# A change to a kernel

A Trainium2 kernel in raw Bass. Each change is traced through the code before it is run; then its result is given, and at the end why.

## The inputs

From the reference program:

~~~python
kernel_name = 'mk_cond_seq_d2_seqx_r4_045e4b'
~~~

The reference program's inputs, by name, type and shape:

~~~text
x: float32 [32, 256, 256]
cond_256: float32 [32, 64]
L0_cond_norm_w: float32 [256, 64]
L0_cond_up_w: float32 [2048, 256]
L0_cond_down_w: float32 [256, 1024]
L1_cond_Wd: float32 [128, 256]
L1_cond_bd: float32 [128]
L1_cond_Wu: float32 [256, 128]
L1_cond_bu: float32 [256]
L1_cond_Wdd: float32 [32768, 64]
L1_cond_bdd: float32 [32768]
L1_cond_Wdu: float32 [32768, 64]
L1_cond_bdu: float32 [32768]
~~~

## The kernel

This version passes the check below. Parts that the changes do not touch are left out, as marked.

~~~python
from contextlib import ExitStack
import concourse.bass as bass
from concourse import mybir
F32 = mybir.dt.float32
F16 = mybir.dt.float16
BF16 = mybir.dt.bfloat16
I32 = mybir.dt.int32
ALU = mybir.AluOpType
ACT = mybir.ActivationFunctionType
AX = mybir.AxisListType
P = 128
B, S, D = 32, 256, 256
C = 64
FF = 1024
BN = 128
TPB = S // P
NT = B * TPB
KD = D // P
JF = FF // P
NC = FF // 512
DELTA_SCALE = 0.1
RMS_EPS = 1e-6
QUANT_EPS = 1e-5
QMAX = 127.0
ROUND = 1.5 * 2.0 ** 23
RSQRT_GUESS = float(0x5F3759DF)
GCH = 16
BCH = 8
CHUNK = GCH * P
NGC = P // GCH
NBK = P // BCH
NGEN = 2 * NGC
GENERATED = 2 * NGEN
POOL_COLS = 1152
POOL_PIECES = 4
U_SCALE = 256.0
W_SCALE = 256.0
C_SCALE = 16.0
A_SCALE = 256.0
XT_SLOTS = 2
XN_SLOTS = 4
QT_SLOTS = 3
AM_SLOTS = 8
# ... lines 44 to 46 left out
AD_SLOTS = 3
OUT_SLOTS = 3
N_BASE = 4
N_SMALL = 2
N_NEWTON = 11
IDLE_FIRST = 9
IDLE_SECOND = 4
LAST_T = NT - 1
LAST_B = B - 1
HALF = FF // 2
ACT_COLS = 3 * P
PIECE = HALF // 2
DOWN = 3
FIRST = 4
CHUNK_STEP = [FIRST + 1 + q for q in range(NGEN)]
def adapter_step(b):
    return max(2 * b + 7, CHUNK_STEP[-1] + 4 + (4 * b + 2) // 3)
ADAPT = [adapter_step(b) for b in range(B)]
def adapter_splits(s):
    return [b for b in range(B) if (min(ADAPT[b] - 2, NT - 4 + b - (B - 4)) if b < LAST_B else NT - 2) == s]
def scales(s):
    return [b for b in range(3, B) if 2 * b - 2 == s]
def downs(s, c):
    late = {(4, 1): [0], (5, 0): [1], (5, 1): [2]}
    return late.get((s, c), [s - DOWN] if c == 0 and s - DOWN >= 3 else [])
def residuals(s):
    return {4: [0], 5: [1]}.get(s, [s - DOWN] if s - DOWN >= 3 else [])
def chunk(s, lag):
    return [q for q in range(NGEN) if CHUNK_STEP[q] + lag == s]
def sequences(s, lead):
    return [b for b in range(B) if ADAPT[b] - lead == s]
def outputs(s):
    return sequences(s, -1)
def split_tiles(s):
    return [t for t in range(NT) if max(ADAPT[t // TPB] - 4 + t % TPB, t + DOWN) == s]
def after(engine, semaphore, count):
    if count > 0:
        engine.wait_ge(semaphore, count)
def build(nc, xT, xn, condT, norm_wT, up_wT, down_wT, WdT, bd, WuT, bu, WddT, bddT, WduT, bduT, out):
    with ExitStack() as ctx:
        def sb(name, shape, dt):
            return ctx.enter_context(nc.sbuf_tensor(name, shape, dt))
        def sem(name):
            return ctx.enter_context(nc.semaphore(name))
# ... lines 91 to 96 left out
        cdiag_hi = sb("cdiag_hi", [P, 2, B], F16)
        cdiag_lo = sb("cdiag_lo", [P, 2, B], F16)
        scaleT = sb("scaleT", [P, KD, B], F32)
        stage = sb("stage", [P, 2, CHUNK], F32)
        wsplit = sb("wsplit", [P, 2, 2, CHUNK], F16)
# ... lines 102 to 105 left out
        base = sb("base", [P, 2, 256], F32)
        adapt = sb("adapt", [P, 2, B, 256], F32)
# ... lines 108 to 130 left out
        bias_raw = x1[:, JF + 1:JF + 3]
# ... lines 132 to 145 left out
        bank = [ctx.enter_context(nc.psum_tensor(f"bank{i}", [P, 512], F32)) for i in range(8)]
# ... lines 147 to 150 left out
        gen_ps = [bank[5], bank[6], bank[7]]
# ... lines 152 to 181 left out
        base_ready = sem("base_ready")
        w_scaled = sem("w_scaled")
        w_hi_p = sem("w_hi_p")
        w_hi_v = sem("w_hi_v")
        w_lo_v = sem("w_lo_v")
        w_lo_p = sem("w_lo_p")
        gen_full = sem("gen_full")
        gen_done = sem("gen_done")
        first_xs_hi = sem("first_xs_hi")
        xs_hi_done = sem("xs_hi_done")
# ... lines 192 to 224 left out
        qT_a_done = sem("qT_a_done")
        qT_v_done = sem("qT_v_done")
        late_x1_hi_done = sem("late_x1_hi_done")
        last_x1_hi_done = sem("last_x1_hi_done")
        late_lo_done = sem("late_lo_done")
        x_turned = sem("x_turned")
        x61T_done = sem("x61T_done")
        x62T_done = sem("x62T_done")
        x63T_hi_done = sem("x63T_hi_done")
        x63T_lo_done = sem("x63T_lo_done")
        stored_last = sem("stored_last")
        mid_done = sem("mid_done")
        o_full = sem("o_full")
        outb_done = sem("outb_done")
        out_done = sem("out_done")
        stored = [sem(f"stored{i}") for i in range(OUT_SLOTS)]
        def u_banks(t, c):
            return (second_val[c], second_gate[c]) if t == 1 else (u_val[c], u_gate[c])
        def gel_of(t, c):
            return second_gel[:, c] if t == 1 else gel[:, c]
        def hid_of(t):
            return early_hid[t - 2] if t in (2, 3) else hid[:, t % 2]
        def up_part(part, c, k):
            return part[:, c, k].rearrange("p v f -> p (v f)")
        def slot_count(n, slots):
            return 16 * (n // slots + 1)
        def ad_views(b, w):
            src = adapt[:, w, b, :].rearrange("p (x h m) -> p h x m", h=2, x=NBK)
            hi, lo = (part[:, w].rearrange("p (h x m) -> p h x m", h=2, x=NBK) for part in ad_parts(b))
            return src, hi, lo
        def ad_parts(b):
            if b >= B - 2:
                return late_ad_hi[:, b - B + 2], late_ad_lo[:, b - B + 2]
            return ad_hi[:, b % AD_SLOTS], ad_lo[:, b % AD_SLOTS]
        def mids(b):
            return (late_mid, late_mid_hi, late_mid_lo) if b in (B - 3, LAST_B) else (mid[:], mid_hi[:], mid_lo[:])
        block = ctx.enter_context(nc.Block())
        @block.sync
        def _(sp):
            def load_x(b):
                after(sp, xs_done, b - XT_SLOTS + 1)
                sp.dma_start(xT_s[:, b % XT_SLOTS], xT[b]).then_inc(ld_xT[b % XT_SLOTS], 16)
                after(sp, x1_done, (b - XN_SLOTS + 1) * TPB)
                sp.dma_start(xn_s[:, b % XN_SLOTS], xn[b]).then_inc(ld_xn[b % XN_SLOTS], 16)
            def load_chunk(q):
                after(sp, w_lo_v, q - 1)
                after(sp, w_lo_p, q - 1)
                src, at = (WddT, q) if q < NGC else (WduT, q - NGC)
                sp.dma_start(stage[:, q % 2, :], src[:, at * CHUNK:(at + 1) * CHUNK]).then_inc(ld_stage[q % 2], 16)
            def transpose_q(t):
                sp.wait_ge(qn_done, t + 1)
                after(sp, y_full, t - QT_SLOTS + 1)
                sp.sem_inc(turn)
                sp.dma_start(qT[:, t % QT_SLOTS], qn[:, t % 2], transpose=True).then_inc(qT_done[t % QT_SLOTS], 16)
            def transpose_x1(t):
                if t < LAST_T - 4:
                    sp.wait_ge(x1_lo_done, t + 1)
                else:
                    sp.wait_ge(late_lo_done, t - LAST_T + 5)
                after(sp, mid_full, t // TPB - X1T_SLOTS + 1)
                sp.sem_inc(turn)
                sp.dma_start(x1T[:, t // TPB % X1T_SLOTS, :, t % TPB], x1n[:, t % X1N_SLOTS].rearrange("p h d -> p (h d)"),
                             transpose=True).then_inc(x1T_done[t % X1N_SLOTS], 16)
            def store(b):
                sp.wait_ge(out_done, b + 1)
                sp.dma_start(out[b], out_s[:, b % OUT_SLOTS]).then_inc(stored[b % OUT_SLOTS], 16)
            def store_last_first():
                sp.wait_ge(out_done, B)
                sp.dma_start(out[LAST_B, :, 0], late_out[:, 0]).then_inc(stored_last, 16)
# ... lines 294 to 300 left out
            for i in range(2):
                part = slice(i * JF * D // 2, (i + 1) * JF * D // 2)
                sp.dma_start(raw_down[:, part], down_wT[:, part]).then_inc(ld_down[i], 16)
            load_x(2)
            for i, (w, b) in enumerate(((WdT, bddT), (WuT, bduT))):
                sp.dma_start(base[:, i, :], w).then_inc(ld_base, 16)
                sp.dma_start(bias_raw[:, i], b).then_inc(ld_base, 16)
            load_chunk(0)
            sp.dma_start(bd_col[:], bd).then_inc(ld_small, 16)
            sp.dma_start(bu_row[:], bu.to_broadcast([P, D])).then_inc(ld_small, 16)
            load_chunk(1)
            load_x(3)
            for s in range(NT):
# ... lines 314 to 317 left out
                for b in sequences(s, -2):
                    store(b)
                if s % TPB == 0 and 3 < s // TPB + 2 < B:
                    load_x(s // TPB + 2)
                for q in chunk(s, -2):
# ... lines 323 to 329 left out
            for i in range(OUT_SLOTS):
                sp.wait_ge(stored[i], 16 * len(range(i, B - 2, OUT_SLOTS)))
            sp.wait_ge(stored_last, 16 * (TPB + 1))
        @block.gpsimd
        def _(pool):
            nc.gpsimd.memset(threehalf[:], 1.5).then_inc(const_ready, 1)
            nc.gpsimd.memset(zero[:], 0.0).then_inc(const_ready, 1)
            nc.gpsimd.memset(cdiag_hi[:], 0.0).then_inc(const_ready, 1)
            nc.gpsimd.memset(cdiag_lo[:], 0.0).then_inc(const_ready, 1)
            nc.gpsimd.memset(ones[:], 1.0).then_inc(const_ready, 1)
            def low_part(q):
                pool.wait_ge(w_hi_p, q + 1)
                piece = POOL_COLS // POOL_PIECES
                for i in range(POOL_PIECES):
                    cols = slice(CHUNK - POOL_COLS + i * piece, CHUNK - POOL_COLS + (i + 1) * piece)
                    ins = nc.gpsimd.tensor_tensor(wsplit[:, q % 2, 1, cols], stage[:, q % 2, cols],
                                                  wsplit[:, q % 2, 0, cols], ALU.subtract)
                ins.then_inc(w_lo_p, 1)
            def rsqrt(b):
                nh, y, tmp = nwt[:, 1], nwt[:, 2], nwt[:, 3]
                pool.wait_ge(guess_done, b * 2 + 2)
                for n in range(3):
                    at = (b - 1) * N_NEWTON + 4 * n
                    if n:
                        pool.wait_ge(newton, at)
                    nc.gpsimd.tensor_tensor(tmp, y, y, ALU.mult).then_inc(newton, 1)
                    pool.wait_ge(newton, at + 1)
                    nc.gpsimd.tensor_tensor(tmp, tmp, nh, ALU.mult).then_inc(newton, 1)
                    pool.wait_ge(newton, at + 2)
                    nc.gpsimd.tensor_tensor(tmp, tmp, threehalf[:], ALU.add).then_inc(newton, 1)
                    pool.wait_ge(newton, at + 3)
                    if n < 2:
                        nc.gpsimd.tensor_tensor(y, y, tmp, ALU.mult).then_inc(newton, 1)
                    else:
                        after(pool, hid_done, (b - XN_SLOTS + 1) * TPB * NC)
                        nc.gpsimd.tensor_tensor(rms[:, b % XN_SLOTS], y, tmp, ALU.mult).then_inc(rms_done, 1)
            def dequantization(t):
                if t == 0:
                    pool.wait_ge(tern_ready, 1)
                pool.wait_ge(amax127_done, t + 1)
                a = amax[:, t % AM_SLOTS]
                nc.gpsimd.tensor_tensor(a[:, 3:4], a[:, 1:2], wsum[:, 1:2], ALU.mult).then_inc(deq_done, 1)
            def adapter_low(b):
                pool.wait_ge(ad_hi_done, b * 2 + 2)
                for w in range(2):
                    src, hi, lo = ad_views(b, w)
                    ins = nc.gpsimd.tensor_tensor(lo, src, hi, ALU.subtract)
                ins.then_inc(ad_done, 1)
            def identity():
                pool.wait_ge(const_ready, 5)
                for out_i in (ident, ident_b[:]):
                    nc.gpsimd.affine_select(out_i, ones[:], [[-1, P]], ALU.is_equal, 0.0, base=0, channel_multiplier=1
                                            ).then_inc(ident_ready, 1)
            def residual_low(t):
                if t < LAST_T - 2:
                    pool.wait_ge(x1_hi_done, t + 1)
                else:
                    pool.wait_ge(late_x1_hi_done, t - LAST_T + 3)
                parts = x1n[:, t % X1N_SLOTS]
                nc.gpsimd.tensor_tensor(parts[:, 1], x1[:, t % X1_SLOTS], parts[:, 0], ALU.subtract
                                        ).then_inc(late_lo_done, 1)
            def output_bias_last(i):
                pool.wait_ge(x1_done, LAST_T + i)
                nc.gpsimd.tensor_tensor(late_out[:, i], x1[:, (LAST_T - 1 + i) % X1_SLOTS], bu_row[:], ALU.add
                                        ).then_inc(outb_done, 1)
            def output_bias(b):
                if b == 0:
                    pool.wait_ge(ld_small, 16 * N_SMALL)
                pool.wait_ge(x1_done, b * TPB + TPB)
                after(pool, stored[b % OUT_SLOTS], 16 * (b // OUT_SLOTS))
                for i in range(TPB):
                    nc.gpsimd.tensor_tensor(out_s[:, b % OUT_SLOTS, i], x1[:, (b * TPB + i) % X1_SLOTS], bu_row[:], ALU.add
                                            ).then_inc(outb_done, 1)
            def output_bias_tile(b, i):
                pool.wait_ge(x1_done, b * TPB + i + 1)
                pool.wait_ge(stored[b % OUT_SLOTS], 16 * (b // OUT_SLOTS))
                nc.gpsimd.tensor_tensor(out_s[:, b % OUT_SLOTS, i], x1[:, (b * TPB + i) % X1_SLOTS], bu_row[:], ALU.add
                                        ).then_inc(outb_done, 1)
            def base_sum():
                pool.wait_ge(ld_base, 16 * N_BASE)
                nc.gpsimd.tensor_scalar(bias_raw, bias_raw, DELTA_SCALE, None, ALU.mult).then_inc(base_ready, 1)
                pool.wait_ge(base_ready, 1)
                nc.gpsimd.tensor_tensor(base[:], base[:], bias_raw, ALU.add).then_inc(base_ready, 1)
                pool.wait_ge(base_ready, 2)
                nc.gpsimd.tensor_scalar(base[:], base[:], A_SCALE, None, ALU.mult).then_inc(base_ready, 1)
            def split_cond():
                pool.wait_ge(ld_cond, 16 * 2)
                pool.wait_ge(ld_cond_again, 16)
                nc.gpsimd.tensor_scalar(cond16[:], cond2[:], C_SCALE, None, ALU.mult).then_inc(cond16_ready, 1)
                pool.wait_ge(const_ready, 4)
                pool.wait_ge(cond16_ready, 1)
                for half in range(2):
                    rows = slice(half * C, (half + 1) * C)
                    nc.gpsimd.tensor_scalar(cdiag_hi[rows, half], cond16[rows], 1.0, None, ALU.mult
                                            ).then_inc(cdiag_ready, 1)
                pool.wait_ge(cdiag_ready, 2)
                for half in range(2):
                    rows = slice(half * C, (half + 1) * C)
                    nc.gpsimd.tensor_tensor(cdiag_lo[rows, half], cond16[rows], cdiag_hi[rows, half], ALU.subtract
                                            ).then_inc(cdiag_ready, 1)
                pool.wait_ge(cdiag_ready, 4)
            def middle_low(b):
                pool.wait_ge(relu_done, b * 2 + 2)
                whole, hi, lo = mids(b)
                nc.gpsimd.tensor_tensor(lo, whole, hi, ALU.subtract).then_inc(mid_done, 1)
            split_cond()
            rsqrt(1)
            rsqrt(2)
            for t in range(FIRST - 2):
                dequantization(t)
            for s in range(FIRST, NT):
                for b in sequences(s, -1):
# ... lines 442 to 451 left out
                if s == LAST_T - 1:
                    residual_low(LAST_T - 4)
                for b in adapter_splits(s):
                    adapter_low(b)
                if s == NT - 4:
                    identity()
            output_bias(B - 3)
            dequantization(LAST_T - 1)
            residual_low(LAST_T - 3)
            middle_low(B - 4)
            dequantization(LAST_T)
            residual_low(LAST_T - 2)
            output_bias_tile(B - 2, 1)
            middle_low(B - 3)
            residual_low(LAST_T - 1)
            output_bias_tile(B - 2, 0)
            output_bias_last(0)
            output_bias_last(1)
            middle_low(B - 2)
        @block.scalar
        def _(act):
            def high_part(q):
                act.wait_ge(ld_stage[q % 2], slot_count(q, 2))
                after(act, gen_full, 2 * q - 2)
                first, rest = slice(CHUNK - POOL_COLS, CHUNK), slice(0, CHUNK - POOL_COLS)
                nc.scalar.activation(stage[:, q % 2, first], stage[:, q % 2, first], ACT.Copy, scale=W_SCALE
                                     ).then_inc(w_scaled, 1)
                nc.scalar.activation(wsplit[:, q % 2, 0, rest], stage[:, q % 2, rest], ACT.Copy, scale=W_SCALE
                                     ).then_inc(w_hi_v, 1)
                act.wait_ge(w_scaled, q + 1)
                nc.scalar.copy(wsplit[:, q % 2, 0, first], stage[:, q % 2, first]).then_inc(w_hi_p, 1)
            def scaled_high(b):
                act.wait_ge(scale_ready, 1)
                act.wait_ge(ld_xT[b % XT_SLOTS], slot_count(b, XT_SLOTS))
                after(act, u_full, (b - 1) * TPB * NC)
                for k in range(KD):
                    nc.scalar.activation(xs_hi[:, b % 2, k], xT_s[:, b % XT_SLOTS, k], ACT.Copy,
                                         scale=scaleT[:, k, b:b + 1]).then_inc(xs_hi_done, 1)
            def squares(b):
                after(act, sq_done, b * TPB)
                act.wait_ge(ld_xn[b % XN_SLOTS], slot_count(b, XN_SLOTS))
                after(act, ms_done, b - XN_SLOTS + 1)
                for i in range(TPB):
                    nc.scalar.activation(sq_junk[:, i], xn_s[:, b % XN_SLOTS, i], ACT.Square,
                                         accum_out=ssum[:, b % XN_SLOTS, i:i + 1]).then_inc(sq_done, 1)
            def gelu(t, c):
                if c == 0 and t % TPB == 0:
                    act.wait_ge(rms_done, t // TPB + 1)
                held = 0 if t == 2 else t - 1
                if t != 1:
                    after(act, hid_done, held * NC + c + 1)
                act.wait_ge(u_full, (c * TPB + t if t < TPB else t * NC + c) + 1)
                nc.scalar.activation(gel_of(t, c), u_banks(t, c)[1][:], ACT.Gelu,
                                     scale=rms[:, t // TPB % XN_SLOTS, t % TPB:t % TPB + 1]).then_inc(gelu_done, 1)
            def gelu_piece(i):
                after(act, hid_done, LAST_T * NC)
                act.wait_ge(u_full, LAST_T * NC + 2 + i)
                nc.scalar.activation(gel[:, 1, i * PIECE:(i + 1) * PIECE], piece_gate[i][:, 0:PIECE], ACT.Gelu,
                                     scale=rms[:, LAST_B % XN_SLOTS, LAST_T % TPB:LAST_T % TPB + 1]).then_inc(gelu_done, 1)
            def quantize(t):
                act.wait_ge(qscale_done, t + 1)
                part = hid_of(t)[:, 0:ACT_COLS] if t == LAST_T else hid_of(t)
                nc.scalar.activation(part, part, ACT.Copy, bias=ROUND,
                                     scale=amax[:, t % AM_SLOTS, 2:3]).then_inc(q_done, 1)
            def quantized(t):
                act.wait_ge(q_done, t + 1)
                if t >= 2:
                    act.wait_ge(qT_done[(t - 2) % QT_SLOTS], slot_count(t - 2, QT_SLOTS))
                cols = slice(0, ACT_COLS if t == LAST_T else FF)
                nc.scalar.activation(qn[:, t % 2, cols], hid_of(t)[:, cols], ACT.Copy, bias=-ROUND).then_inc(qn_done, 1)
            def residual_high(t):
                act.wait_ge(x1_done, t + 1)
                if t >= X1N_SLOTS:
                    act.wait_ge(x1T_done[t % X1N_SLOTS], slot_count(t - X1N_SLOTS, X1N_SLOTS))
                nc.scalar.copy(x1n[:, t % X1N_SLOTS, 0], x1[:, t % X1_SLOTS]).then_inc(x1_hi_done, 1)
            def qT_evacuate():
                act.wait_ge(y_full, LAST_T - QT_SLOTS + 1)
                for i in range(2):
                    act.wait_ge(q_turned, 2 * i + 2)
                    nc.scalar.copy(qT[:, LAST_T % QT_SLOTS, 2 * i:2 * i + 2].rearrange("p f q -> p (f q)"),
                                   qT_ps[i][:, 0:2 * P]).then_inc(qT_a_done, 1)
            def x61_evacuate():
                act.wait_ge(mid_full, B - 2 - X1T_SLOTS + 1)
                act.wait_ge(x_turned, 1)
                nc.scalar.copy(x1T[:, (B - 2) % X1T_SLOTS, :, 1], x61_ps[:].rearrange("p (c q) -> p c q", q=P)
                               ).then_inc(x61T_done, 1)
            def residual_high_last():
                act.wait_ge(x1_done, LAST_T + 1)
                act.wait_ge(x1T_done[LAST_T % X1N_SLOTS], slot_count(LAST_T - X1N_SLOTS, X1N_SLOTS))
                nc.scalar.copy(x1n[:, LAST_T % X1N_SLOTS, 0], x1[:, LAST_T % X1_SLOTS]).then_inc(last_x1_hi_done, 1)
            def x63_evacuate():
                act.wait_ge(mid_full, LAST_B - X1T_SLOTS + 1)
                act.wait_ge(x_turned, 3)
                nc.scalar.copy(x1T[:, LAST_B % X1T_SLOTS, 0:KD, 1],
                               x63_hi_ps[:, 0:KD * P].rearrange("p (c q) -> p c q", q=P)).then_inc(x63T_hi_done, 1)
                act.wait_ge(x_turned, 4)
                nc.scalar.copy(x1T[:, LAST_B % X1T_SLOTS, KD:2 * KD, 1],
                               x63_lo_ps[:, 0:KD * P].rearrange("p (c q) -> p c q", q=P)).then_inc(x63T_lo_done, 1)
            def relu_last():
                act.wait_ge(mid_done, B - 2)
                act.wait_ge(o_full, B - 2)
                for i in range(TPB):
                    cols = slice(i * P, (i + 1) * P)
                    act.wait_ge(mid_full, LAST_B + 1 + i)
                    nc.scalar.activation(late_mid[:, cols], last_mid_ps[i][:, 0:P], ACT.Relu, bias=bd_col[:, 0:1],
                                         scale=1.0 / A_SCALE).then_inc(relu_done, 1)
            def relu(b):
                if b == 0:
# ... lines 560 to 567 left out
                for dst in mids(b)[0:2]:
                    nc.scalar.activation(dst, mid_ps[:, 0:S], ACT.Relu, bias=bd_col[:, 0:1],
                                         scale=1.0 / A_SCALE).then_inc(relu_done, 1)
            act.dma_start(normw, norm_wT).then_inc(ld_cond, 16)
            act.dma_start(cond2[C:2 * C, :], condT).then_inc(ld_cond_again, 16)
            act.wait_ge(const_ready, 2)
            nc.scalar.activation(warm[:], zero[:], ACT.Gelu)
            def absolute_sum(i):
                part = slice(i * JF * D // 2, (i + 1) * JF * D // 2)
                act.wait_ge(ld_down[i], 16)
                nc.scalar.activation(tern[:].rearrange("p j d -> p (j d)")[:, part], raw_down[:, part], ACT.Abs,
                                     accum_out=wsum[:, 3 * i:3 * i + 1]).then_inc(absum_ready, 1)
# ... lines 580 to 604 left out
            for s in range(FIRST, NT):
# ... lines 606 to 620 left out
                for q in chunk(s, 0):
                    high_part(q)
                if s % TPB == 0 and 1 < s // TPB + 1 < B:
                    scaled_high(s // TPB + 1)
                for b in scales(s + 1):
# ... lines 626 to 634 left out
            residual_high_last()
            relu(B - 2)
            x63_evacuate()
            relu_last()
            act.wait_ge(out_done, B - 1)
            act.dma_start(out[B - 2], out_s[:, (B - 2) % OUT_SLOTS]).then_inc(stored_last, 16)
            act.wait_ge(out_done, B + 1)
            act.dma_start(out[LAST_B, :, 1], late_out[:, 1]).then_inc(stored_last, 16)
        @block.vector
        def _(dve):
            dve.wait_ge(scale_full, 1)
            nc.vector.tensor_scalar(scaleT[:], mid_ps[:, 0:KD * B].rearrange("p (k b) -> p k b", k=KD),
                                    1.0, None, ALU.add).then_inc(scale_ready, 1)
            def first_scaled_high():
                dve.wait_ge(scale_ready, 1)
                dve.wait_ge(ld_xT[0], 16)
                for k in range(KD):
                    nc.vector.tensor_scalar(xs_hi[:, 0, k], xT_s[:, 0, k], scaleT[:, k, 0:1], None, ALU.mult
                                            ).then_inc(first_xs_hi, 1)
            def low_part(q):
                cols = slice(0, CHUNK - POOL_COLS)
                dve.wait_ge(w_hi_v, q + 1)
                nc.vector.scalar_tensor_tensor(out=wsplit[:, q % 2, 1, cols], in0=stage[:, q % 2, cols], scalar=W_SCALE,
                                               in1=wsplit[:, q % 2, 0, cols], op0=ALU.mult, op1=ALU.subtract
                                               ).then_inc(w_lo_v, 1)
            def evacuate(q, n):
                w = q // NGC
                at = (q % NGC * 2 + n) * 2 * BCH
                if q == 0:
                    dve.wait_ge(base_ready, 3)
                dve.wait_ge(gen_full, 2 * q + n + 1)
                nc.vector.scalar_tensor_tensor(
                    out=adapt[:, w, :, at:at + 2 * BCH].rearrange("p b m -> p m b"),
                    in0=gen_ps[(2 * q + n) % 3][:].rearrange("p (m b) -> p m b", b=B),
                    scalar=DELTA_SCALE * A_SCALE / (W_SCALE * C_SCALE),
                    in1=base[:, w, at:at + 2 * BCH].unsqueeze(2).to_broadcast([P, 2 * BCH, B]),
                    op0=ALU.mult, op1=ALU.add).then_inc(gen_done, 1)
            def ternary_first():
                dve.wait_ge(absum_full, 1)
                nc.vector.tensor_scalar(wsum[:, 1:2], sum_ps, 1.0 / (D * FF), QUANT_EPS, ALU.mult, ALU.max
                                        ).then_inc(tern_ready, 1)
                dve.wait_ge(tern_ready, 1)
                nc.vector.reciprocal(wsum[:, 2:3], wsum[:, 1:2]).then_inc(tern_ready, 1)
                dve.wait_ge(tern_ready, 2)
                nc.vector.tensor_scalar(raw_down, raw_down, wsum[:, 2:3], ROUND, ALU.mult, ALU.add
                                        ).then_inc(tern_ready, 1)
            def ternary_second():
                dve.wait_ge(tern_ready, 3)
                nc.vector.tensor_scalar(raw_down, raw_down, ROUND + 1.0, ROUND - 1.0, ALU.min, ALU.max
                                        ).then_inc(tern_ready, 1)
            def ternary_third():
                dve.wait_ge(tern_ready, 4)
                nc.vector.tensor_scalar(tern[:].rearrange("p j d -> p (j d)"), raw_down, ROUND, None,
                                        ALU.subtract).then_inc(tern_ready, 1)
            def scaled_low(b):
                if b == 0:
                    dve.wait_ge(first_xs_hi, KD)
                else:
                    dve.wait_ge(xs_hi_done, b * KD)
                for k in range(KD):
                    ins = nc.vector.scalar_tensor_tensor(
                        out=xs_lo[:, b % 2, k], in0=xT_s[:, b % XT_SLOTS, k], scalar=scaleT[:, k, b:b + 1],
                        in1=xs_hi[:, b % 2, k], op0=ALU.mult, op1=ALU.subtract)
                ins.then_inc(xs_done, 1)
            def rsqrt_guess(b):
                dve.wait_ge(sq_done, b * TPB + TPB)
                after(dve, rms_done, b)
                nc.vector.tensor_scalar(nwt[:, 0], ssum[:, b % XN_SLOTS], U_SCALE ** 2 / D, RMS_EPS * U_SCALE ** 2,
                                        ALU.mult, ALU.add).then_inc(ms_done, 1)
                dve.wait_ge(ms_done, b + 1)
                nc.vector.tensor_scalar(nwt[:, 2].bitcast(I32), nwt[:, 0].bitcast(I32), -0.5, RSQRT_GUESS,
                                        ALU.mult, ALU.add).then_inc(guess_done, 1)
                nc.vector.tensor_scalar(nwt[:, 1], nwt[:, 0], -0.5, None, ALU.mult).then_inc(guess_done, 1)
            def gate(t, c):
                dve.wait_ge(gelu_done, t * NC + c + 1)
                if c == 0 and t >= 4:
                    after(dve, qn_done, t - 1 if t >= 6 else t - 3)
                nc.vector.scalar_tensor_tensor(
                    out=hid_of(t)[:, c * 512:(c + 1) * 512], in0=u_banks(t, c)[0][:],
                    scalar=rms[:, t // TPB % XN_SLOTS, t % TPB:t % TPB + 1], in1=gel_of(t, c),
                    op0=ALU.mult, op1=ALU.mult).then_inc(hid_done, 1)
            def quant_scale(t):
                a = amax[:, t % AM_SLOTS]
                dve.wait_ge(hid_done, t * NC + NC)
                nc.vector.tensor_reduce(a[:, 0:1], hid_of(t), AX.X, ALU.max, apply_absolute_value=True
                                        ).then_inc(amax_done, 1)
                dve.wait_ge(amax_done, t + 1)
                nc.vector.tensor_scalar(a[:, 1:2], a[:, 0:1], QUANT_EPS, 1.0 / QMAX, ALU.max, ALU.mult
                                        ).then_inc(amax127_done, 1)
                dve.wait_ge(amax127_done, t + 1)
                nc.vector.reciprocal(a[:, 2:3], a[:, 1:2]).then_inc(qscale_done, 1)
            def gate_piece(i):
                dve.wait_ge(gelu_done, LAST_T * NC + 2 + i)
                cols = slice(HALF + i * PIECE, HALF + (i + 1) * PIECE)
                nc.vector.scalar_tensor_tensor(
                    out=hid[:, LAST_T % 2, cols], in0=piece_val[i][:, 0:PIECE],
                    scalar=rms[:, LAST_B % XN_SLOTS, LAST_T % TPB:LAST_T % TPB + 1], in1=gel[:, 1, i * PIECE:(i + 1) * PIECE],
                    op0=ALU.mult, op1=ALU.mult).then_inc(hid_done, 1)
            def maximum_second():
                cols = slice(HALF, HALF + PIECE)
                a = amax[:, LAST_T % AM_SLOTS]
                dve.wait_ge(hid_done, LAST_T * NC + 2)
                dve.wait_ge(amax_done, LAST_T + 2)
                nc.vector.tensor_reduce(a[:, 1:2], hid[:, LAST_T % 2, cols], AX.X, ALU.max, apply_absolute_value=True
                                        ).then_inc(amax_done, 1)
                dve.wait_ge(amax_done, LAST_T + 3)
                nc.vector.tensor_tensor(a[:, 0:1], a[:, 0:1], a[:, 1:2], ALU.max).then_inc(amax_done, 1)
            def maximum_first():
                dve.wait_ge(hid_done, LAST_T * NC + 1)
                a = amax[:, LAST_T % AM_SLOTS]
                nc.vector.tensor_reduce(a[:, 0:1], hid[:, LAST_T % 2, 0:HALF], AX.X, ALU.max, apply_absolute_value=True
                                        ).then_inc(amax_done, 1)
                dve.wait_ge(amax_done, LAST_T + 1)
                nc.vector.tensor_scalar(a[:, 0:1], a[:, 0:1], QUANT_EPS, None, ALU.max).then_inc(amax_done, 1)
            def quantize_last():
                slot = LAST_T % 2
# ... lines 751 to 766 left out
            def residual_high(t):
                dve.wait_ge(x1_done, t + 1)
                dve.wait_ge(x1T_done[t % X1N_SLOTS], slot_count(t - X1N_SLOTS, X1N_SLOTS))
                nc.vector.tensor_copy(x1n[:, t % X1N_SLOTS, 0], x1[:, t % X1_SLOTS]).then_inc(late_x1_hi_done, 1)
            def qT_evacuate():
                dve.wait_ge(y_full, LAST_T - QT_SLOTS + 1)
                for i in range(2):
                    dve.wait_ge(q_turned, 2 * i + 1)
                    nc.vector.tensor_copy(qT[:, LAST_T % QT_SLOTS, 4 + 2 * i:6 + 2 * i].rearrange("p f q -> p (f q)"),
                                          qT_ps[2 + i][:, 0:2 * P]).then_inc(qT_v_done, 1)
            def x62_evacuate():
                dve.wait_ge(mid_full, LAST_B - X1T_SLOTS + 1)
                dve.wait_ge(x_turned, 2)
                nc.vector.tensor_copy(x1T[:, LAST_B % X1T_SLOTS, :, 0], x62_ps[:].rearrange("p (c q) -> p c q", q=P)
                                      ).then_inc(x62T_done, 1)
            def split_last():
                dve.wait_ge(o_full, B - 2)
                for i in range(TPB):
                    cols = slice(i * P, (i + 1) * P)
                    dve.wait_ge(relu_done, LAST_B * 2 + 1 + i)
                    nc.vector.tensor_copy(late_mid_hi[:, cols], late_mid[:, cols]).then_inc(last_mid_hi_done, 1)
                    dve.wait_ge(last_mid_hi_done, i + 1)
                    nc.vector.tensor_tensor(late_mid_lo[:, cols], late_mid[:, cols], late_mid_hi[:, cols], ALU.subtract
                                            ).then_inc(last_mid_done, 1)
            def total_last():
                for i in range(TPB):
                    dve.wait_ge(o_full, LAST_B + 1 + i)
                    dve.wait_ge(outb_done, LAST_B * TPB + i + 1)
                    nc.vector.scalar_tensor_tensor(out=late_out[:, i], in0=last_out_ps[i][:, 0:D], scalar=1.0 / A_SCALE,
                                                   in1=late_out[:, i], op0=ALU.mult, op1=ALU.add).then_inc(out_done, 1)
            def residual(t):
                dve.wait_ge(y_full, t + 1)
                dve.wait_ge(deq_done, t + 1)
                after(dve, outb_done, t - X1_SLOTS + 1)
                after(dve, x1_lo_done, t - X1_SLOTS + 1)
                nc.vector.scalar_tensor_tensor(
                    out=x1[:, t % X1_SLOTS], in0=(late_y_ps if t == LAST_T - 1 else y_ps)[:, 0:D], scalar=amax[:, t % AM_SLOTS, 3:4],
                    in1=xn_s[:, t // TPB % XN_SLOTS, t % TPB], op0=ALU.mult, op1=ALU.add).then_inc(x1_done, 1)
            def residual_low(t):
                if t < LAST_T:
                    dve.wait_ge(x1_hi_done, t + 1)
                else:
                    dve.wait_ge(last_x1_hi_done, 1)
                parts = x1n[:, t % X1N_SLOTS]
                nc.vector.tensor_tensor(parts[:, 1], x1[:, t % X1_SLOTS], parts[:, 0], ALU.subtract
                                        ).then_inc(x1_lo_done, 1)
            def adapter_high(b):
                if b < B - 2:
                    after(dve, o_full, b - AD_SLOTS + 1)
                if b == 0:
                    dve.wait_ge(gen_done, GENERATED)
                for w in range(2):
                    src, hi, _ = ad_views(b, w)
                    nc.vector.tensor_scalar(hi, src, 1.0, None, ALU.mult).then_inc(ad_hi_done, 1)
            def total(b):
                dve.wait_ge(o_full, b + 1)
                dve.wait_ge(outb_done, b * TPB + TPB)
                o = out_s[:, b % OUT_SLOTS].rearrange("p t d -> p (t d)")
                nc.vector.scalar_tensor_tensor(out=o, in0=out_ps[b % 2][:], scalar=1.0 / A_SCALE,
                                               in1=o, op0=ALU.mult, op1=ALU.add).then_inc(out_done, 1)
            def rsqrt_first():
                nh, y, tmp = nwt[:, 1], nwt[:, 2], nwt[:, 3]
# ... lines 829 to 918 left out
        def _(pe):
            def idle(n):
                for _ in range(n):
                    nc.tensor.matmul(out_ps[0][:, 0:P], ones[:], ones[:], start=True, stop=True)
# ... lines 923 to 944 left out
            def up_first_end(t, c):
                cols = slice(t * P, (t + 1) * P)
                for k in range(KD):
                    if t == 0:
                        pe.wait_ge(up_ready, c * KD + k + 1)
                    for v, dst in enumerate(u_banks(t, c)):
                        ins = nc.tensor.matmul(dst[:], xs_hi[:, 0, k, cols], up_lo[:, c, k, v, :],
                                               start=False, stop=(k == KD - 1))
                ins.then_inc(u_full, 1)
            def up(t, c):
# ... lines 955 to 960 left out
                for k in range(KD):
                    passes = ((xs_hi, up_hi), (xs_hi, up_lo), (xs_lo, up_hi))
                    for n, (a, w) in enumerate(passes):
                        if t % TPB == 0 and c == 0 and k == 0 and a is xs_lo:
                            pe.wait_ge(xs_done, t // TPB + 1)
                        for v, dst in enumerate(u_banks(t, c)):
                            ins = nc.tensor.matmul(dst[:], a[:, t // TPB % 2, k, cols], w[:, c, k, v, :],
                                                   start=(k == 0 and n == 0), stop=(k == KD - 1 and n == 2))
                ins.then_inc(u_full, 1)
            def down(t):
                if t == 0:
                    pe.wait_ge(tern_ready, 5)
                pe.wait_ge(qT_done[t % QT_SLOTS], slot_count(t, QT_SLOTS))
                if t < LAST_T - 1:
                    after(pe, x1_done, t)
                else:
                    pe.wait_ge(out_done, B - 4)
                for f in range(JF):
                    ins = nc.tensor.matmul((late_y_ps if t == LAST_T - 1 else y_ps)[:, 0:D], qT[:, t % QT_SLOTS, f], tern[:, f],
                                           start=(f == 0), stop=(f == JF - 1))
                ins.then_inc(y_full, 1)
            def up_last(i):
                pe.wait_ge(gelu_done, LAST_T * NC + i)
                pe.wait_ge(hid_done, LAST_T * NC + i)
                cols = slice(LAST_T % TPB * P, (LAST_T % TPB + 1) * P)
                for k in range(KD):
                    for n, (a, w) in enumerate(((xs_hi, up_hi), (xs_hi, up_lo), (xs_lo, up_hi))):
                        for v, dst in enumerate((piece_val[i], piece_gate[i])):
                            ins = nc.tensor.matmul(dst[:, 0:PIECE], a[:, LAST_B % 2, k, cols],
                                                   w[:, 1, k, v, i * PIECE:(i + 1) * PIECE],
                                                   start=(k == 0 and n == 0), stop=(k == KD - 1 and n == 2))
                ins.then_inc(u_full, 1)
            def q_transpose():
                pe.wait_ge(ident_ready, 2)
                pe.wait_ge(hid_done, LAST_T * NC + 3)
                pe.wait_ge(last_qn_done, 1)
                for n, pair in enumerate((2, 0, 3, 1)):
                    if n == 1:
                        pe.wait_ge(qn_done, NT)
                    for j in range(2):
                        f = 2 * pair + j
                        ins = nc.tensor.matmul(qT_ps[pair][:, j * P:(j + 1) * P], qn[:, LAST_T % 2, f * P:(f + 1) * P],
                                               ident_b[:], start=True, stop=True)
                    ins.then_inc(q_turned, 1)
            def down_last():
                pe.wait_ge(x1_done, LAST_T - 1)
                order = ((2, qT_v_done, 1), (0, qT_a_done, 1), (3, qT_v_done, 2), (1, qT_a_done, 2))
                for n, (pair, arrived, count) in enumerate(order):
                    pe.wait_ge(arrived, count)
                    if n == 2:
                        pe.wait_ge(late_lo_done, 3)
                        x_transpose(LAST_T - 2, x61_ps, (0, 1))
                    for j in range(2):
                        f = 2 * pair + j
                        ins = nc.tensor.matmul(y_ps[:, 0:D], qT[:, LAST_T % QT_SLOTS, f], tern[:, f],
                                               start=(n == 0 and j == 0), stop=(n == 3 and j == 1))
                ins.then_inc(y_full, 1)
            def x_transpose(t, dst, parts):
                for c, part in enumerate(parts):
                    for k in range(KD):
                        at = (c * KD + k) * P
                        ins = nc.tensor.matmul(dst[:, at:at + P], x1n[:, t % X1N_SLOTS, part, k * P:(k + 1) * P], ident,
                                               start=True, stop=True)
                ins.then_inc(x_turned, 1)
            def generate(q):
                if q == 0:
                    pe.wait_ge(cdiag_ready, 4)
                pe.wait_ge(w_lo_v, q + 1)
                pe.wait_ge(w_lo_p, q + 1)
                for n in range(2):
                    after(pe, gen_done, 2 * q + n - 2)
                    for m in range(BCH):
                        dst = gen_ps[(2 * q + n) % 3][:].rearrange("p (h m b) -> p m h b", h=2, m=BCH)[:, m]
                        cols = slice((n * BCH + m) * P, (n * BCH + m + 1) * P)
                        passes = ((0, cdiag_hi), (0, cdiag_lo), (1, cdiag_hi))
                        for k, (part, moving) in enumerate(passes):
                            ins = nc.tensor.matmul(dst, wsplit[:, q % 2, part, cols], moving[:],
                                                   start=(k == 0), stop=(k == len(passes) - 1))
                    ins.then_inc(gen_full, 1)
            def middle(b):
                for i in range(TPB):
                    t = b * TPB + i
                    if t == LAST_T - 2:
                        pe.wait_ge(x61T_done, 1)
                    else:
                        pe.wait_ge(x1T_done[t % X1N_SLOTS], slot_count(t, X1N_SLOTS))
                pe.wait_ge(ad_done, b + 1)
                after(pe, relu_done, b * 2)
                for k in range(KD):
                    hi, lo = ad_parts(b)
                    passes = ((hi, 0), (hi, 1), (lo, 0))
                    for n, (w, part) in enumerate(passes):
                        x1k = x1T[:, b % X1T_SLOTS, part * KD + k].rearrange("p t q -> p (t q)")
                        ins = nc.tensor.matmul(mid_ps[:, 0:S], w[:, 0, k * P:(k + 1) * P], x1k,
                                               start=(k == 0 and n == 0), stop=(k == KD - 1 and n == 2))
                ins.then_inc(mid_full, 1)
            def output(b):
                pe.wait_ge(mid_done, b + 1)
                after(pe, out_done, b - 1)
                if b == B - 3:
                    pe.wait_ge(x1_done, LAST_T)
                (_, m_hi, m_lo), (w_hi, w_lo) = mids(b), ad_parts(b)
                for i in range(TPB):
                    passes = ((m_hi, w_hi), (m_hi, w_lo), (m_lo, w_hi))
                    for n, (a, w) in enumerate(passes):
                        ins = nc.tensor.matmul(out_ps[b % 2][:, i * D:(i + 1) * D], a[:, i * P:(i + 1) * P],
                                               w[:, 1], start=(n == 0), stop=(n == 2))
                ins.then_inc(o_full, 1)
            def middle_last(i):
                hi, lo = ad_parts(LAST_B)
                pe.wait_ge(ad_done, LAST_B + 1)
                if i == 1:
                    pe.wait_ge(x61T_done, 1)
                    pe.wait_ge(x63T_hi_done, 1)
                else:
                    pe.wait_ge(x62T_done, 1)
                for n, (w, part) in enumerate(((hi, 0), (lo, 0), (hi, 1))):
                    if i == 1 and n == 2:
                        pe.wait_ge(x63T_lo_done, 1)
                    for k in range(KD):
                        ins = nc.tensor.matmul(last_mid_ps[i][:, 0:P], w[:, 0, k * P:(k + 1) * P],
                                               x1T[:, LAST_B % X1T_SLOTS, part * KD + k, i],
                                               start=(k == 0 and n == 0), stop=(k == KD - 1 and n == 2))
                ins.then_inc(mid_full, 1)
            def output_last():
                w_hi, w_lo = ad_parts(LAST_B)
                for i in range(TPB):
                    pe.wait_ge(last_mid_done, i + 1)
                    passes = ((late_mid_hi, w_hi), (late_mid_hi, w_lo), (late_mid_lo, w_hi))
                    for n, (a, w) in enumerate(passes):
                        ins = nc.tensor.matmul(last_out_ps[i][:, 0:D], a[:, i * P:(i + 1) * P], w[:, 1],
                                               start=(n == 0), stop=(n == 2))
                    ins.then_inc(o_full, 1)
            for s in range(NT):
# ... lines 1095 to 1104 left out
                if s == 2:
                    pe.wait_ge(hid_done, NC + 1)
                    pe.wait_ge(absum_ready, 2)
                    nc.tensor.matmul(sum_ps, ones[:], wsum[:, 0:1], start=True, stop=False)
                    nc.tensor.matmul(sum_ps, ones[:], wsum[:, 3:4], start=False, stop=True).then_inc(absum_full, 1)
                for t in downs(s, 0):
                    down(t)
# ... lines 1112 to 1142 left out
def kernel(x, cond_256, L0_cond_norm_w, L0_cond_up_w, L0_cond_down_w, L1_cond_Wd, L1_cond_bd, L1_cond_Wu,
# ... lines 1144 to 1166 left out
    args = [nc.dram_tensor(f"in_{n}", a.shape, F32, kind="ExternalInput").ap() for n, a in arrays.items()]
    args.append(nc.dram_tensor("out_0", (B, P, TPB, D), F32, kind="ExternalOutput").ap())
# ... lines 1169 to 1172 left out
~~~

## The check

Each version is built for the chip and then run in the instruction-level simulator with its race detector on. The run must end, and the outputs must be finite and agree with the reference within bounds. A version can fail by a data race, a semaphore race, a deadlock, NaN or inf, wrong values, a read of memory that it has not written, or a refusal by the build. The simulator fills memory that was never written with NaN and refuses most reads of bytes that still belong to an earlier tile.

## Change 1, to the kernel above

~~~diff
--- before.py
+++ after.py
@@ -476,10 +476,10 @@
                 first, rest = slice(CHUNK - POOL_COLS, CHUNK), slice(0, CHUNK - POOL_COLS)
                 nc.scalar.activation(stage[:, q % 2, first], stage[:, q % 2, first], ACT.Copy, scale=W_SCALE
                                      ).then_inc(w_scaled, 1)
+                act.wait_ge(w_scaled, q + 1)
+                nc.scalar.copy(wsplit[:, q % 2, 0, first], stage[:, q % 2, first]).then_inc(w_hi_p, 1)
                 nc.scalar.activation(wsplit[:, q % 2, 0, rest], stage[:, q % 2, rest], ACT.Copy, scale=W_SCALE
                                      ).then_inc(w_hi_v, 1)
-                act.wait_ge(w_scaled, q + 1)
-                nc.scalar.copy(wsplit[:, q % 2, 0, first], stage[:, q % 2, first]).then_inc(w_hi_p, 1)
             def scaled_high(b):
                 act.wait_ge(scale_ready, 1)
                 act.wait_ge(ld_xT[b % XT_SLOTS], slot_count(b, XT_SLOTS))
@@ -1034,8 +1034,10 @@
                         cols = slice((n * BCH + m) * P, (n * BCH + m + 1) * P)
                         passes = ((0, cdiag_hi), (0, cdiag_lo), (1, cdiag_hi))
                         for k, (part, moving) in enumerate(passes):
-                            ins = nc.tensor.matmul(dst, wsplit[:, q % 2, part, cols], moving[:],
-                                                   start=(k == 0), stop=(k == len(passes) - 1))
+                            for h in range(2):
+                                rows = slice(h * C, (h + 1) * C)
+                                ins = nc.tensor.matmul(dst[:, h], wsplit[rows, q % 2, part, cols], moving[rows, h],
+                                                       start=(k == 0), stop=(k == len(passes) - 1))
                     ins.then_inc(gen_full, 1)
             def middle(b):
                 for i in range(TPB):
~~~

### Trace

1. The hunks, in order.
   - Hunk 1, ACT `high_part(q)`: the wait on `w_scaled` and the copy into `wsplit[:, q % 2, 0, first]` (`w_hi_p`) move ahead of the activation into the `rest` columns (`w_hi_v`).
   - Hunk 2, PE `generate(q)`: each full-height matmul becomes two, over rows 0..63 and 64..127, writing `dst[:, h]` in bank 5, 6 or 7 from `wsplit[rows, ...]` and `moving[rows, h]`.

2. Does the new ACT order break a handshake? `w_scaled` rises once per chunk: at q=0 the wait needs 1, at q=7 it needs 8, at q=15 it needs 16. The scaling activation directly above carries that increment, so the same-engine read of `stage[first]` stays guarded and no cycle arises. `first` is columns 896..2047 and `rest` is 0..895, which are disjoint. Nothing in the moved copy reads what the `rest` activation writes.

3. Does a consumer take `w_hi_p` as meaning that the `rest` activation is finished, or the reverse? The Pool `low_part` waits `w_hi_p, q + 1` and touches columns 896..2047 only. The DVE `low_part` waits `w_hi_v, q + 1` and touches 0..895 only. `generate(q)` waits `w_lo_v, q + 1` and `w_lo_p, q + 1`, which follow both high parts.

4. Can refills or slot reuse overtake the moved reads? `load_chunk(q)` waits `w_lo_v` and `w_lo_p` to q - 1: for q=2 both reach 1, so chunk 0's reads of both column ranges are over. Overwriting `wsplit` waits `gen_full, 2 * q - 2`: for q=2 that is 2, both halves of chunk 0. This wait still stands before either write. Hunk 1 closes.

5. Operands of hunk 2. `dst` is `[P, 2, 32]` after indexing m, so `dst[:, h]` is `[128, 32]`. The stationary slice is `[64, 128]`, the moving slice `[64, 32]`, both starting at partition 0 or 64, with equal contraction rows. The Trainium skill's tensor-engine page allows operand starts at 0/32/64/96. These shapes give no ground for a refusal.

6. Are the moving bytes written and is the arithmetic split sound? `split_cond` writes `cdiag_hi[rows, half]` and `cdiag_lo[rows, half]` for exactly these two blocks, and q=0 waits `cdiag_ready, 4`. The omitted blocks (rows of one half, column of the other) hold the memset 0.0. Summing only 64 rows per h therefore equals the former 128-row sum, provided that three passes accumulate into each h.

7. Do they accumulate? Take q=0, n=0, m=0: bank 5, h=0 at fp32 columns 0..31, h=1 at columns 256..287. Both lie in one 2 KiB bank, and each output spans all four quadrants. The loop nests h inside k, so the order is:
   - k=0, h=0, `start=True`: clears the bank's bits, writes hi·chi to columns 0..31 and sets their bits.
   - k=0, h=1, `start=True`: clears the whole bank's bits again, columns 0..31 included, and writes columns 256..287.
   - k=1, h=0, `start=False`: bits are clear, so hi·clo overwrites hi·chi.
   - k=1, h=1: bits set, adds.
   - k=2, h=0: adds lo·chi to hi·clo. k=2, h=1: adds.
   The Trainium skill's PSUM page states this case: a second `first_mm` in the same bank and quadrant makes the other open group's next matmul overwrite its partial sum, with no error.

8. Does it repeat everywhere? A middle trip q=7, n=1, m=4 uses index (15 % 3) = 0, bank 5, columns 128..159 for h=0 and 384..415 for h=1, with the same sequence. The last, q=15, n=1, m=7, uses 31 % 3 = 1, bank 6, columns 224..255 and 480..511. Each h=0 block loses its leading product. Finished blocks of earlier m keep their data, since only bits are cleared.

9. Where do the values go? `evacuate` reads the bank and adds `DELTA_SCALE * A_SCALE / (W_SCALE * C_SCALE)` times it to `base`, giving `adapt`. Half of the generated entries keep only the two fp16 correction terms, so their conditioning is practically absent. `adapter_high` consumes them in every sequence. The values are finite.

10. Counts and ordering: `ins.then_inc(gen_full, 1)` stays outside m and h, so two increments per q remain, attached to the last h=1 matmul, and matmuls complete in order. The two h matmuls come from different row tiles and write one bank × quadrant with no synchronisation, which the PSUM page says can collide. That is a second fault, a possible bank conflict; whether the checker reports it is not settled by the code.

11. Ranking: the lost h=0 product occurs on every schedule, while the row-tile conflict depends on overlap and on its being modelled. The forecast is wrong finite values, with a reported bank conflict as the alternative.

Verdict before the run: it gives wrong values (chance of passing: 3 in 100).

### Result

The version failed with a data race.

~~~text
PsumBankConflict: PSUM bank conflict (core 0): PE WRITE(bank5) and the earlier PE WRITE(bank5) both use PSUM bank 5, partitions 0-31, and nothing orders them: the earlier instruction is PE instruction #218 and engine PE is only synchronized with PE instructions through #185. PSUM collision: two Tensor Engine matmuls from different row tiles (stationary operands at SBUF partitions 0 and 64, tiling mode 64x128) write the same PSUM bank quadrant (partitions 0-127 and 0-127) without ordering. The PE array runs different row tiles of one tiling mode concurrently; on trn2 this is NRT error 1004 (PSUM_COLLISION) at 4 or more fp32 columns per matmul and silently wrong sums at 1-2 columns.
Prior Instruction I-5627 :  PE Matmult wait:S[w_lo_p]>=1 out=[dt.float32@bank5_set:[[512, 128], [1, 32]]] in=[dt.float16@cdiag_hi_set:[[64, 64], [1, 32]], dt.float16@wsplit_set:[[8192, 64], [1, 128]]] start_tensor_calc=True stop_tensor_calc=False tile_size=(64, 128) tile_position=(0, 0) 
Current Instruction I-5628 :  PE Matmult out=[dt.float32@bank5_set+256:[[512, 128], [1, 32]]] in=[dt.float16@cdiag_hi_set+4128:[[64, 64], [1, 32]], dt.float16@wsplit_set+524288:[[8192, 64], [1, 128]]] start_tensor_calc=True stop_tensor_calc=False tile_size=(64, 128) tile_position=(64, 0) 
~~~

## Trying a fix

Step 10 found it: I-5627 (tile position 0) and I-5628 (position 64) both write bank 5, unordered. A repair can separate the row tiles with a completion wait. Finishing all h=0 groups first also mends step 7's lost products; separate banks would reshape `evacuate`.

~~~diff
--- before.py
+++ after.py
@@ -188,4 +188,5 @@
         gen_full = sem("gen_full")
         gen_done = sem("gen_done")
+        gen_half = sem("gen_half")
         first_xs_hi = sem("first_xs_hi")
         xs_hi_done = sem("xs_hi_done")
@@ -1030,14 +1031,16 @@
                 for n in range(2):
                     after(pe, gen_done, 2 * q + n - 2)
-                    for m in range(BCH):
-                        dst = gen_ps[(2 * q + n) % 3][:].rearrange("p (h m b) -> p m h b", h=2, m=BCH)[:, m]
-                        cols = slice((n * BCH + m) * P, (n * BCH + m + 1) * P)
-                        passes = ((0, cdiag_hi), (0, cdiag_lo), (1, cdiag_hi))
-                        for k, (part, moving) in enumerate(passes):
-                            for h in range(2):
-                                rows = slice(h * C, (h + 1) * C)
+                    for h in range(2):
+                        if h == 1:
+                            pe.wait_ge(gen_half, 2 * q + n + 1)
+                        rows = slice(h * C, (h + 1) * C)
+                        for m in range(BCH):
+                            dst = gen_ps[(2 * q + n) % 3][:].rearrange("p (h m b) -> p m h b", h=2, m=BCH)[:, m]
+                            cols = slice((n * BCH + m) * P, (n * BCH + m + 1) * P)
+                            passes = ((0, cdiag_hi), (0, cdiag_lo), (1, cdiag_hi))
+                            for k, (part, moving) in enumerate(passes):
                                 ins = nc.tensor.matmul(dst[:, h], wsplit[rows, q % 2, part, cols], moving[rows, h],
                                                        start=(k == 0), stop=(k == len(passes) - 1))
-                    ins.then_inc(gen_full, 1)
+                        ins.then_inc((gen_half, gen_full)[h], 1)
             def middle(b):
                 for i in range(TPB):
~~~

Within a bank, all 24 matmuls of h=0 complete before h=1 starts, and each three-pass sum closes before another start flag clears the bits. Bank reuse still waits on `gen_done`, which follows the h=1 increment. `gen_half` reaches 2q+n+1 from instructions already issued, so no deadlock arises; `gen_full` keeps two increments per chunk. One more semaphore, and left-out uses of banks 5 to 7, are the remaining risks; both look small. Chance of passing: 88 in 100.

The patched version passed the check.

The run confirms that the patched version passes; it was not run on a chip. The patch cures both faults: `gen_half` orders the two row tiles within each bank, and the h-outer order leaves one accumulation group open at a time. The split and hunk 1 stay, though hunk 1 was not tested alone. What is given up is any overlap of the two halves in one bank. A completion wait is not the only possible repair: a bank per half would also keep the row tiles apart, but `evacuate` and the rotation of the three banks would have to change.

## Why change 1 failed

The rule that decides the case is in the message and in the Trainium skill's PSUM page: different row tiles of one tiling mode may not write one bank quadrant unordered. Disjoint columns do not help, because the conflict is per bank and quadrant. The kernel before the change used all 128 rows in each of these matmuls, so it had a single row tile here.

A chip would be harmed: the PSUM page measured error 1004 from 4 fp32 columns up, and each matmul here writes 32. This kernel on a chip: not run.

The trace in hindsight. Step 10 found the real cause but called it "a possible bank conflict" and held that whether the checker reports it "is not settled by the code". Step 11 then ranked it below the lost product because it "depends on overlap". The check needs only that nothing orders the pair, and the printed loop shows that: h=0 and h=1 are adjacent, with `rows` starting at 0 and 64, one bank and no wait between them. The conflict is present at the first pair, before the h=0 matmul of k=1 can overwrite anything.

Step 10's "matmuls complete in order" supports the `gen_full` count but does not keep the pair apart. Step 5 noted the two start partitions without asking what they mean for concurrency.

Steps 7 and 8 recount the second fault correctly by the PSUM page. The message for change 1 reports only the bank conflict, so the wrong values were not observed.

To carry over. When a full-height matmul is split into row blocks, check that blocks with different start partitions never write one PSUM bank quadrant without ordering. For this check, rank such a pair of one tiling mode as certain at its first issue, ahead of value errors that need later instructions; on a chip the collision needs the two to overlap.
